# A change to a kernel

A Trainium2 kernel in raw Bass. Each change is traced through the code before it is run; then its result is given, and at the end why.

## The inputs

From the reference program:

~~~python
kernel_name = 'mk_seq_preln_d2_jaxref_r8_2b0eb3'
~~~

The reference program's inputs, by name, type and shape:

~~~text
L0_attn_x: float32 [4, 1024, 128]
L0_attn_ln1_g: float32 [128]
L0_attn_ln1_b: float32 [128]
L0_attn_Wq: float32 [128, 1024]
L0_attn_bq: float32 [1024]
L0_attn_Wk: float32 [128, 1024]
L0_attn_bk: float32 [1024]
L0_attn_Wv: float32 [128, 1024]
L0_attn_bv: float32 [1024]
L0_attn_Wg: float32 [128, 1024]
L0_attn_bg: float32 [1024]
L0_attn_decay_logit: float32 [16]
L0_attn_Wo: float32 [1024, 128]
L0_attn_bo: float32 [128]
L0_attn_ln2_g: float32 [128]
L0_attn_ln2_b: float32 [128]
L0_attn_W1: float32 [128, 512]
L0_attn_b1: float32 [512]
L0_attn_W2: float32 [512, 128]
L0_attn_b2: float32 [128]
L0_ffn_Wg: float32 [128, 16]
L0_ffn_bg: float32 [16]
L0_ffn_bias: float32 [16]
L0_ffn_W1: float32 [16, 128, 256]
L0_ffn_b1: float32 [16, 256]
L0_ffn_W2: float32 [16, 256, 128]
L0_ffn_b2: float32 [16, 128]
L1_attn_Wq: float32 [128, 128]
L1_attn_bq: float32 [128]
L1_attn_Wk: float32 [128, 128]
L1_attn_bk: float32 [128]
L1_attn_Wv: float32 [128, 128]
L1_attn_bv: float32 [128]
L1_attn_Wo: float32 [128, 128]
L1_attn_bo: float32 [128]
L1_ffn_Wq: float32 [128, 128]
L1_ffn_bq: float32 [128]
L1_ffn_Wk: float32 [128, 128]
L1_ffn_bk: float32 [128]
L1_ffn_Wv: float32 [128, 128]
L1_ffn_bv: float32 [128]
L1_ffn_Wo: float32 [128, 128]
L1_ffn_bo: float32 [128]
L1_ffn_Wg: float32 [128, 8]
L1_ffn_bg: float32 [8]
L1_ffn_W1: float32 [8, 128, 512]
L1_ffn_b1: float32 [8, 512]
L1_ffn_W2: float32 [8, 512, 128]
L1_ffn_b2: float32 [8, 128]
L1_ffn_g1: float32 [128]
L1_ffn_be1: float32 [128]
L1_ffn_g2: float32 [128]
L1_ffn_be2: float32 [128]
~~~

## The kernel

This version passes the check below. Parts that the changes do not touch are left out, as marked.

~~~python
import numpy as np
import concourse.bass as bass
from concourse import mybir
from contextlib import ExitStack, contextmanager
F32 = mybir.dt.float32
F32R = mybir.dt.float32r
U32 = mybir.dt.uint32
ALU = mybir.AluOpType
ACT = mybir.ActivationFunctionType
AX = mybir.AxisListType
B, L, D = 4, 1024, 128
P = 128
NT = L // P
HALF = 512
NH = L // HALF
TPH = HALF // P
CH = 16 * 64 // P
FF = 512 // P
HEADS, DH = 16, 8
GH = 4
NG = HEADS // GH
GR = GH * DH
# ... lines 23 to 29 stand in the diff
COLS, at = {}, 0
for name, n in (("ln1_g", 1), ("ln1_b", 1), ("bq", CH), ("bk", CH), ("bv", CH), ("bg", CH), ("decay", CH),
                ("ln2_g", 1), ("ln2_b", 1), ("b1", FF),
                ("att0_bq", 1), ("att0_bk", 1), ("att0_bqr", 1), ("att0_bkr", 1),
                ("att1_bq", 1), ("att1_bk", 1), ("att1_bqr", 1), ("att1_bkr", 1)):
    COLS[name] = (at, at + n)
    at += n
NCOLS = at
ROWS = {name: i for i, name in enumerate(("bo", "b2", "att0_bv", "att0_bo", "att1_bv", "att1_bo",
                                          "g1", "be1", "g2", "be2"))}
GATES = {name: i for i, name in enumerate(("moe0_bg", "moe0_bias", "moe1_bg"))}
FIRST_LOADS = 12
INV = 8
# ... lines 43 to 51 left out
def stage(nc, *names):
    with ExitStack() as ctx:
        sems = [ctx.enter_context(nc.semaphore(n)) for n in names]
# ... lines 55 to 57 left out
        first = 0
        for n in range(1, len(numbers) + 1):
            if n == len(numbers) or numbers[n] != numbers[n - 1] + 1:
                nc.gpsimd.sem_clear(range(numbers[first], numbers[n - 1] + 1))
                first = n
        nc.all_engine_barrier()
def chain(eng, sem):
    done = [0]
    def link(ins):
        done[0] += 1
        ins.then_inc(sem, 1)
        eng.wait_ge(sem, done[0])
    return link
NORM = ("step", "var_ready", "std_ready", "tile_ready", "turned", "y_copied")
def norm_vector(dve, t, sems, src, dst, twice=None, row_gain=None, row_shift=None):
    step, var_ready, std_ready, tile_ready = sems[:4]
    link = chain(dve, step)
    ways = 1 if twice is None else 2
    var, std, rstd, tmp = (t[k][:, 0:ways, :] for k in ("var", "std", "rstd", "tmp"))
    for i in range(NT):
        last = dve.bn_stats(t["stats"][:, i, :], src[:, i, :])
    link(last)
    for i in range(NT):
        last = dve.bn_aggr(t["mv"][:, i, :], t["stats"][:, i, :])
    link(last)
    last = dve.tensor_scalar(t["var"][:, 0, :], t["mv"][:, :, 1], EPS, None, ALU.add)
    if twice is not None:
        last = dve.tensor_scalar(t["var"][:, 1, :], t["mv"][:, :, 1], 1 + EPS, EPS * EPS, ALU.mult, ALU.add)
# ... lines 86 to 92 left out
    for way, to in ((1, twice), (0, dst)):
        if to is None:
            continue
        for i in range(NT):
            last = dve.tensor_scalar(to[:, i, :], src[:, i, :], t["mv"][:, i, 0:1], t["rstd"][:, way, i:i + 1],
# ... lines 98 to 104 left out
def norm_scalar_root(act, t, sems, ways=1):
    act.wait_ge(sems[1], 1)
    act.activation(t["std"][:, 0:ways, :], t["var"][:, 0:ways, :], ACT.Sqrt).then_inc(sems[2], 1)
def norm_scalar_copy(act, t, sems, dst_t, gain=None, shift=None, bank0=0):
    turned, y_copied = sems[4:6]
    for h in range(NH):
        act.wait_ge(turned, TPH * (h + 1))
        out, bank = dst_t[:, h * HALF:(h + 1) * HALF], t["psum"][:, bank0 + h, :]
        if gain is None:
            act.activation(out, bank, ACT.Copy).then_inc(y_copied, 1)
        else:
            act.activation(out, bank, ACT.Identity, scale=gain, bias=shift).then_inc(y_copied, 1)
def norm_tensor(pe, t, sems, dst, bank0=0):
    for i in range(NT):
        pe.wait_ge(sems[3], i + 1)
        pe.transpose(t["psum"][:, bank0 + i // TPH, (i % TPH) * P:(i % TPH + 1) * P], dst[:, i, :],
                     t["ident"][:, :]).then_inc(sems[4], 1)
def split_inputs(act, t, sems, high):
    for h in range(NH):
        act.wait_ge(sems[5], h + 1)
        s = slice(h * HALF, (h + 1) * HALF)
        act.activation(t["y_high"][:, s], t["y_f"][:, s], ACT.Copy).then_inc(high, 1)
def take_low_inputs(dve, t, high):
    for h in range(NH):
# ... lines 129 to 134 stand in the diff
        def _(sp):
            sp.wait_ge(t["first_loaded"], 16 * (FIRST_LOADS - 4))
        @block.vector
        def _(dve):
            norm_vector(dve, t, sems, t["x"](), t["xn"], twice=t["yn"])
            for i in range(4):
                dve.wait_ge(w_high, i + 1)
                dve.tensor_tensor(w.low[:, i, :], t["ffh"][:, i, :], w.high[:, i, :].bitcast(F32),
                                  ALU.subtract)
            take_low_inputs(dve, t, high)
        @block.scalar
        def _(act):
            norm_scalar_root(act, t, sems, 2)
            act.wait_ge(t["weights_loaded"], 16 * 4)
            for i in range(4):
                act.activation(w.high[:, i, :], t["ffh"][:, i, :], ACT.Copy).then_inc(w_high, 1)
            norm_scalar_copy(act, t, sems, t["y_f"], t["col"]("ln1_g"), t["col"]("ln1_b"))
            split_inputs(act, t, sems, high)
        @block.tensor
        def _(pe):
            norm_tensor(pe, t, sems, t["yn"])
def recurrence(nc, t, w):
    units = [(c, h) for c in range(CH) for h in range(NH)]
    NB, LAG, BANKS = 3, 2, 6
    psum, col = t["psum"], t["col"]
    with stage(nc, *NORM, "proj_done", "act_used", "dve_used", "scanned", "gated", "out_done", "x_added", "x_summed") as \
            (block, *sems, proj_done, act_used, dve_used, scanned, gated, out_done, x_added, x_summed):
        @block.tensor
        def _(pe):
            def project(u):
                c, h = units[u]
                for i, m in enumerate((2, 1, 3, 0)):
# ... lines 167 to 170 left out
                    for k, (a, y) in enumerate(((w.high, "y_high"), (w.high, "y_low"), (w.low, "y_high"))):
                        last = pe.matmul(psum[:, n % BANKS, :], a[:, m, c * P:(c + 1) * P],
                                         t[y][:, h * HALF:(h + 1) * HALF], start=(k == 0), stop=(k == 2))
                    last.then_inc(proj_done, 1)
            def output(u):
                c, h = units[u]
                pe.wait_ge(gated, u + 1)
                for i in range(TPH):
                    last = pe.matmul(psum[:, BANKS + h, i * P:(i + 1) * P], t["gated"][:, u % NB, i * P:(i + 1) * P],
# ... lines 180 to 187 left out
            norm_tensor(pe, t, sems, t["xn"])
# ... lines 189 to 202 left out
            norm_scalar_copy(act, t, sems, t["y_t"], col("ln2_g"), col("ln2_b"))
# ... lines 204 to 226 left out
                dve.scalar_tensor_tensor(t["x2"][:, s, :], psum[:, BANKS + h, :].rearrange("p (a d) -> p a d", d=D),
                                         64 ** -0.5, t["x2"][:, s, :], ALU.mult, ALU.add).then_inc(x_summed, 1)
            dve.wait_ge(x_summed, NH)
            norm_vector(dve, t, sems, t["x2"], t["xn"])
        @block.gpsimd
        def _(pool):
            pool.tensor_tensor(t["x2"][:, :, :], t["xn"][:, :, :], t["row"]("bo"), ALU.add).then_inc(x_added, 1)
            for u in range(len(units)):
                pool.wait_ge(scanned, u + 1)
                pool.wait_ge(dve_used, 2 * u + 2)
                if u >= NB:
                    pool.wait_ge(out_done, u - NB + 1)
                pool.tensor_tensor(t["gated"][:, u % NB, :], t["state"][:, u % 2, :], t["qg"][:, u % 2, :],
                                   ALU.mult).then_inc(gated, 1)
def feed_forward(nc, t, w):
    psum, col = t["psum"], t["col"]
# ... lines 243 to 271 left out
        def _(pool):
            link = chain(pool, x_step)
            link(pool.tensor_tensor(t["x"](), t["x"](), t["x2"][:, :, :], ALU.add))
            link(pool.tensor_tensor(t["x"](), t["x"](), t["row"]("b2"), ALU.add))
# ... lines 276 to 286 left out
    lg, mx, ix, sel, wt, tmp = (t[k] for k in ("lg", "mx8", "ix8", "sel", "wt", "tmp2"))
# ... lines 288 to 296 left out
        last = dve.max(mx[:, i, :], lg[:, i, :])
    link(last)
    for i in range(B * NT):
        last = dve.max_index(ix[:, i, :], mx[:, i, :], lg[:, i, :])
# ... lines 301 to 313 left out
    psum, T, TE = t["psum"], B * NT, B * NT * E
    lg, sel, oh0, oh1, both, pos, cnt, upto = (t[k] for k in ("lg", "sel", "oh0", "oh1", "both", "pos", "cnt", "upto"))
    per, end, base = t["per"], t["end"], t["base"]
# ... lines 317 to 321 left out
        def _(act):
            act.wait_ge(to_exp, 1)
            if layer:
                act.activation(lg[:, :, :], lg[:, :, :], ACT.Exp).then_inc(exped, 1)
            else:
                act.activation(t["tmp2"][:, :, 1], t["tmp2"][:, :, 0], ACT.Exp).then_inc(exped, 1)
        @block.tensor
        def _(pe):
            pe.wait_ge(both_ready, 1)
            both_flat = both[:, :, :].rearrange("p t e -> p (t e)")
            pe.matmul(psum[:, 0, 0:TE], t["before"][:, :], both_flat, start=True, stop=True)
            pe.matmul(psum[:, 1, 0:TE], t["ones"][:, :], both_flat, start=True, stop=True).then_inc(counted, 1)
# ... lines 334 to 371 left out
    psum, T = t["psum"], B * NT
    sel, hi, lo, G = t["sel"], t["hi"], t["lo"], INV
# ... lines 374 to 396 left out
        def _(pe):
            for n in range(pairs):
                if n % G == 0:
                    pe.wait_ge(lo_ready, n // G + 1)
                pe.wait_ge(hi_ready, n + 1)
                last = pe.matmul(psum[:, 2, 0:tiles], t["lo_hot"][:, (n // G) % 2, n % G, :],
                                 t["hi_hot"][:, n % (2 * G), 0:tiles], start=(n == 0), stop=(n == pairs - 1))
                last.then_inc(used, 1)
def expert_tiles(nc, t, tiles, F, func):
    psum, W1, W2, B1 = t["psum"], 0, F * P, 2 * F * P
    B2 = B1 + F
    NX, NST = PLACES, 3
    with stage(nc, "staged", "turned", "x_ready", "hidden", "activated", "y_done", "y_ready",
# ... lines 410 to 415 left out
        def _(pool):
            for i in range(tiles):
                if i >= NX:
                    pool.wait_ge(turned, i - NX + 1)
                pool.indirect_dma_start(t["x_in"][:, i % NX, :], None, t["n_rows"],
                                        bass.IndirectOffsetOnAxis(ap=t["token_of"][:, i:i + 1], axis=0))\
                    .then_inc(gathered[i % NX], 16)
        @block.sync
        def _(sp):
            for i in range(tiles):
                sp.wait_ge(y_ready, i + 1)
                sp.dma_start(t["answers"][i * P:(i + 1) * P, :], t["y_out"][:, i % NX, :]).then_inc(stored[i % NX], 16)
            for i in range(tiles - NX, tiles):
                sp.wait_ge(stored[i % NX], 16 * (i // NX + 1))
        @block.tensor
        def _(pe):
            def turn(i):
                pe.wait_ge(gathered[i % NX], gathers[i % NX] + 16 * (i // NX + 1))
                if i >= 2:
                    pe.wait_ge(x_ready, i - 1)
                pe.transpose(psum[:, i % 2, 0:P], t["x_in"][:, i % NX, :], t["ident"][:, :]).then_inc(turned, 1)
# ... lines 437 to 463 left out
        def _(act):
            for i in range(tiles):
                act.wait_ge(hidden, i + 1)
                if i >= 2:
                    act.wait_ge(y_done, i - 1)
                for f in range(F):
                    act.activation(t["hid"][:, i % 2, f, :], psum[:, 2 + i % 2, f * P:(f + 1) * P], func,
                                   bias=t["stage"][:, i % NST, B1 + f:B1 + f + 1]).then_inc(activated, 1)
# ... lines 472 to 488 left out
                dve.tensor_copy(t["stage"][:, i % NST, :], t["ew"][:, bass.ds(e, 1), :]
                                .rearrange("p a c -> p (a c)")).then_inc(staged, 1)
# ... lines 491 to 493 left out
                    x_copy(i)
                if i >= 2:
                    y_copy(i - 2)
                if i + 1 < tiles:
                    stage_weights(i + 1)
def fetch(pool, t, b):
    for i in range(NT):
# ... lines 501 to 519 stand in the diff
        def _(sp):
            sp.wait_ge(sems[3], NT)
            sp.dma_start(t["n_rows"][bass.ds(b * L, L), :].rearrange("(i p) d -> p i d", p=P),
                         t["xn"][:, :, :]).then_inc(stored, 16)
            sp.wait_ge(stored, 16)
        if layer == 1:
            @block.gpsimd
            def _(pool):
                pool.wait_ge(sems[3], NT)
                pool.tensor_copy(t["n_view"](), t["xn"][:, :, :])
        @block.scalar
        def _(act):
            norm_scalar_root(act, t, sems)
            norm_scalar_copy(act, t, sems, t["y_t"])
        @block.tensor
        def _(pe):
            norm_tensor(pe, t, sems, t["xn"])
            for i in range(NT):
                pe.wait_ge(sems[5], i // TPH + 1)
                last = pe.matmul(t["psum"][:, 2, i * E:(i + 1) * E], t["y_t"][:, i * P:(i + 1) * P],
                                 w.gate[layer][:, 0:E], start=True, stop=True)
            last.then_inc(done, 1)
        @block.vector
        def _(dve):
            norm_vector(dve, t, sems, src, t["xn"], row_gain=row_gain, row_shift=row_shift)
            v = t["lg"][:, bass.ds(b * NT, NT), :]
            dve.wait_ge(done, 1)
            dve.tensor_tensor(v, t["psum"][:, 2, 0:NT * E].rearrange("p (t e) -> p t e", e=E),
                              t["grow"](f"moe{layer}_bg", E), ALU.add).then_inc(logit_step, 1)
            if layer == 0:
                dve.wait_ge(logit_step, 1)
# ... lines 551 to 557 stand in the diff
                sp.wait_ge(added, h + 1)
                sp.dma_start(t["out_v"][b, :, h * TPH:(h + 1) * TPH, :], x(h * TPH, TPH))\
                    .then_inc(t["out_stored"], 16)
        @block.gpsimd
# ... lines 562 to 670 stand in the diff
S_BANK, NS = 0, 3
M_BANK, NM = 3, 4
O_BANK = 7
STEPS = NH * NT
LEAD = 24
QUARTER = HALF // 2
UH = UN // NH
WARM = 8
GROUPS = B * NG
def fill_plan():
    plan = [[] for _ in range(GROUPS * STEPS + 8)]
    first = [("max", *divmod(u, UN), k) for u in range(LEAD) for k in range(2)]
# ... lines 683 to 686 left out
    for g in range(GROUPS):
# ... lines 688 to 692 left out
        if g % NG == NG - 1:
            s = STEPS * (g + 1)
            plan[s + 3] += [("turn_o", g // NG, h, 0) for h in range(NH)]
            plan[s + 5] += [("project", g // NG, h, 0) for h in range(NH)]
    return first, plan
def attention(nc, t, w, layer, a):
    psum = t["psum"]
    first, plan = fill_plan()
    fills = first + [f for at in plan for f in at]
    number = {f: n for n, f in enumerate(fills)}
    by_act = [f[0] == "turn_o" for f in fills]
    nsteps = GROUPS * STEPS
    heads = ((2, 0), (3, 1))
    units = [j for _ in range(NT) for step in range(2) for j in heads[step]]
# ... lines 707 to 724 stand in the diff
                    sp.dma_start(a["ks"][r, n, j % KM, :].bitcast(F32), t["parts"][b, 1, h0 + j, :, :])\
                        .then_inc(loaded[n], 16)
            def store_maxima(g, h):
                sp.wait_ge(turned, NH * g + h + 1)
                r = ROWS_QK - 1
                sp.dma_start(a["qs"][r:P:GR, g % NKF, h * HALF:(h + 1) * HALF].bitcast(F32)
                             .rearrange("r (i c) -> r i c", c=P), a["m_row"][:, h, :].bitcast(F32)).then_inc(row[h], 16)
# ... lines 732 to 739 left out
        def _(pe):
# ... lines 741 to 749 left out
            def fill(f):
                kind, g, u, k = f
# ... lines 752 to 766 left out
                elif kind == "turn_out":
                    pe.wait_ge(out_copied, NH * g + u + 1)
                    for i in range(TPH):
                        last = pe.transpose(psum[:, bank, i * P:(i + 1) * P], a["o_raw"][:, u, i * P:(i + 1) * P],
# ... lines 771 to 795 left out
            def weigh(s, part):
# ... lines 797 to 803 left out
                for j in range(GH):
                    last = pe.matmul(psum[GR * j:GR * j + VW, O_BANK, q],
# ... lines 806 to 839 left out
        def _(act):
            def copy_out(g, h):
                act.wait_ge(weighed, STEPS * g + NT * (h + 1))
                if g:
                    act.wait_ge(filled, number["turn_out", g - 1, h, 0] + 1)
                act.activation(a["o_raw"][:, h, :], psum[:, O_BANK, :], ACT.Copy).then_inc(out_copied, 1)
            def copy_o(b):
                for h in range(NH):
                    act.wait_ge(filled, number["turn_o", b, h, 0] + 1)
# ... lines 849 to 855 stand in the diff
                    if j == 0 and s >= NP // GH:
                        act.wait_ge(weighed, s - NP // GH + 1)
                    act.wait_ge(scored, n + 1)
                    act.activation(a["p"][:, n % NP, :], psum[:, S_BANK + n % NS, :], ACT.Exp, scale=DH ** -0.5)\
                        .then_inc(exped, 1)
                    if j == 2 and s and s % NT == 0:
                        copy_out((s - 1) // STEPS, (s - 1) % STEPS // NT)
                if s % (NG * STEPS) == 3 and s > STEPS:
                    copy_o(s // (NG * STEPS) - 1)
            copy_out(GROUPS - 1, NH - 1)
            copy_o(B - 1)
        @block.vector
        def _(dve):
            recips = 0
            for n, (kind, g, u, k) in enumerate(fills):
# ... lines 871 to 874 left out
                if kind == "max":
                    i, j = place(u)
                    c = UH * (i // TPH) + TPH * j + i % TPH
                    dve.tensor_reduce(a["mh"][:, g % 2, c, k:k + 1], psum[:, bank, :], AX.X, ALU.max).then_inc(used, 1)
                    if (u % UH, k) == (UH - 1, 1):
                        h = u // UH
                        dve.wait_ge(used, n + 1 - sum(by_act[:n + 1]))
                        dve.tensor_reduce(a["mx"][:, g % 2, UH * h:UH * (h + 1)], a["mh"][:, g % 2, UH * h:UH * (h + 1), :],
                                          AX.X, ALU.max).then_inc(merged, 1)
                elif kind == "turn_max":
                    if g:
                        dve.wait_ge(row[u], 16 * g)
                    dve.tensor_copy(a["m_row"][:, u, :], psum[0:UH, bank, 0:P]).then_inc(turned, 1)
                    dve.wait_ge(turned, NH * g + u + 1)
                    dve.sem_inc(used, 1)
                elif kind == "turn_out":
                    out = psum[:, bank, :].rearrange("p (i j c) -> p i j c", i=TPH, j=GH)
                    recips += 1
                    dve.reciprocal(a["rs"][:, recips % 2, :, :], out[:, :, :, DH]).then_inc(recip, 1)
                    dve.wait_ge(recip, recips)
                    o = a["o"][:, u * TPH:(u + 1) * TPH, (g % NG) * GR:(g % NG + 1) * GR]\
                        .rearrange("p i (j c) -> p i j c", c=DH)
                    dve.tensor_tensor(o, out[:, :, :, 0:DH],
# ... lines 898 to 903 stand in the diff
    pass
def build(nc, x_in, cols_in, rows_in, gates_in, ident_in, cos_in, sin_in, w0_in, wo_in, w1_in, w2_in,
          att_in, gate_in, consts_in, moe0_in, moe1_in, out):
    with ExitStack() as ctx:
        names = {}
        def sb(name, shape, dt=F32, where=ctx):
            names[name] = names.get(name, 0) + 1
            return where.enter_context(nc.sbuf_tensor(f"{name}_{names[name]}", shape, dt))
        t = {}
        t["psum"] = ctx.enter_context(nc.psum_tensor("psum", [P, 8, HALF], F32))
        for name in ("xn", "x2"):
            t[name] = sb(name, [P, NT, D])
        x_all, n_all = sb("x_all", [P, B * NT, D]), sb("n_all", [P, B * NT, D])
        t["y_t"] = sb("y_t", [P, L])
        cols, rows, gates = sb("cols", [P, NCOLS]), sb("rows", [P, len(ROWS), D]), sb("gates", [P, len(GATES), 16])
        t["rows"] = rows
        t["ident"] = sb("ident", [P, P])
        t["parts"] = nc.dram_tensor("qk_parts", [B, 2, HEADS, ROWS_QK, L], F32).ap()
        t["moe_loaded"] = ctx.enter_context(nc.semaphore("moe_loaded"))
        t["weights_loaded"] = ctx.enter_context(nc.semaphore("weights_loaded"))
        t["first_loaded"] = ctx.enter_context(nc.semaphore("first_loaded"))
        t["decay"] = sb("decay", [P, CH])
        t["stats"], t["mv"] = sb("stats", [P, NT, 6]), sb("mv", [P, NT, 2])
        for name in ("var", "std", "rstd", "tmp"):
            t[name] = sb(name, [P, 2, NT])
        t["col"] = lambda name, i=0: cols[:, COLS[name][0] + i:COLS[name][0] + i + 1]
        t["row"] = lambda name: rows[:, ROWS[name]:ROWS[name] + 1, :].to_broadcast([P, NT, D])
        t["grow"] = lambda name, E: gates[:, GATES[name]:GATES[name] + 1, 0:E].to_broadcast([P, NT, E])
        w = Weights()
        att = sb("att", [P, 2, 6, P])
# ... lines 934 to 947 stand in the diff
        with stage(nc, "loaded") as (block, loaded):
            @block.sync
            def _(sp):
                for to, of in ((x_all[:, 0:NT, :], x_v[:, 0:NT, :]), (cols[:, :], cols_in), (t["ident"][:, :], ident_in)):
                    sp.dma_start(to, of).then_inc(loaded, 16)
                sp.wait_ge(loaded, 48)
            @block.scalar
            def _(act):
                act.wait_ge(loaded, 48)
                lo, hi = COLS["decay"]
                act.activation(t["decay"][:, :], cols[:, lo:hi], ACT.Sigmoid)
# ... lines 959 to 988 left out
        def mixture(layer, E, F, func, tiles, prepare):
            W, T = 2 * F * P + F + D, B * NT
            with ExitStack() as scope:
# ... lines 992 to 1005 left out
                t["stage"] = sb("stage", [P, 3, W], where=scope)
                t["hi"], t["lo"] = sb("hi", [P, T, 2], where=scope), sb("lo", [P, T, 2], where=scope)
# ... lines 1008 to 1017 left out
                for eng in (nc.vector, nc.tensor, nc.gpsimd):
                    eng.wait_ge(t["moe_loaded"], 32 * (layer + 1))
                route(nc, t, layer, E, tiles)
                invert(nc, t, tiles)
                expert_tiles(nc, t, tiles, F, func)
        def fetch_first(scope):
            t["back"] = sb("back", [P, 2, NT, 2, D], where=scope)
            t["mixed"] = sb("mixed", [P, NT, D], where=scope)
            with stage(nc) as (block,):
# ... lines 1027 to 1083 stand in the diff
                lambda b: gate_logits(nc, t, w, 1, b, 8, t["n_view"](), t["row"]("g1"), t["row"]("be1")))
        experts.close()
        with ExitStack() as scope:
            fetch_first(scope)
            for b in range(B):
                t["x"], t["n_view"] = view(x_all, b), view(n_all, b)
                finish(nc, t, b)
            nc.sync.wait_ge(t["out_stored"], 16 * NH * B)
def layout(i):
# ... lines 1093 to 1111 left out
    rows = {"bo": "L0_attn_bo", "b2": "L0_attn_b2", "att0_bv": "L1_attn_bv", "att0_bo": "L1_attn_bo",
            "att1_bv": "L1_ffn_bv", "att1_bo": "L1_ffn_bo", "g1": "L1_ffn_g1", "be1": "L1_ffn_be1",
            "g2": "L1_ffn_g2", "be2": "L1_ffn_be2"}
    row = np.stack([i[rows[n]] for n in ROWS])
# ... lines 1116 to 1120 left out
    att = []
    for wq, wk, wv, wo in ((i["L1_attn_Wq"].T, i["L1_attn_Wk"].T, i["L1_attn_Wv"].T, i["L1_attn_Wo"].T),
                           (i["L1_ffn_Wq"], i["L1_ffn_Wk"], i["L1_ffn_Wv"], i["L1_ffn_Wo"])):
# ... lines 1124 to 1158 left out
~~~

## The check

Each version is built for the chip and then run in the instruction-level simulator with its race detector on. The run must end, and the outputs must be finite and agree with the reference within bounds. A version can fail by a data race, a semaphore race, a deadlock, NaN or inf, wrong values, a read of memory that it has not written, or a refusal by the build. The simulator fills memory that was never written with NaN and refuses most reads of bytes that still belong to an earlier tile.

## Change 1, to the kernel above

~~~diff
--- before.py
+++ after.py
@@ -23,7 +23,7 @@
 VE = DH + 1
 VW = 32
 ROWS_QK = 3 * DH + 1
-PART_STORES = 6
+PAIRS = 3
 KT = 64
 KM = KT // GR
 EPS = 1e-5
@@ -129,6 +129,25 @@
         dve.wait_ge(high, h + 1)
         s = slice(h * HALF, (h + 1) * HALF)
         dve.tensor_tensor(t["y_low"][:, s], t["y_f"][:, s], t["y_high"][:, s].bitcast(F32), ALU.subtract)
+def norm_steps(dve, t, link, sems, nth, src, dst):
+    var_ready, std_ready, tile_ready = sems
+    var, std, rstd, tmp = (t[k][:, 0:1, :] for k in ("var", "std", "rstd", "tmp"))
+    for i in range(NT):
+        last = dve.bn_stats(t["stats"][:, i, :], src[:, i, :])
+    link(last)
+    for i in range(NT):
+        last = dve.bn_aggr(t["mv"][:, i, :], t["stats"][:, i, :])
+    link(last)
+    dve.tensor_scalar(t["var"][:, 0, :], t["mv"][:, :, 1], EPS, None, ALU.add).then_inc(var_ready, 1)
+    dve.wait_ge(std_ready, nth + 1)
+    link(dve.reciprocal(rstd, std))
+    link(dve.tensor_tensor(tmp, rstd, rstd, ALU.mult))
+    link(dve.tensor_tensor(tmp, tmp, var, ALU.mult))
+    link(dve.tensor_scalar(tmp, tmp, -0.5, 1.5, ALU.mult, ALU.add))
+    link(dve.tensor_tensor(rstd, rstd, tmp, ALU.mult))
+    for i in range(NT):
+        dve.tensor_scalar(dst[:, i, :], src[:, i, :], t["mv"][:, i, 0:1], t["rstd"][:, 0, i:i + 1],
+                          ALU.subtract, ALU.mult).then_inc(tile_ready, 1)
 def recurrence_start(nc, t, w):
     with stage(nc, *NORM, "high", "w_high") as (block, *sems, high, w_high):
         @block.sync
@@ -501,19 +520,18 @@
         for k in range(2):
             pool.indirect_dma_start(t["back"][:, b % 2, i, k, :], None, t["answers"],
                                     bass.IndirectOffsetOnAxis(ap=t["slot_of"][:, b * NT + i, k:k + 1], axis=0))\
-                .then_inc(t["fetched"], 16)
-            t["fetches"] += 16
-def combine(dve, t, b, copied, mixed, out, base):
-    dve.tensor_copy(t["w_now"][:, :, :], t["wt"][:, bass.ds(b * NT, NT), :]).then_inc(copied, 1)
-    dve.wait_ge(copied, 1)
+                .then_inc(t["fetched"][b % 2], 16)
+def wait_for_fetch(eng, t, layer, b):
+    eng.wait_ge(t["fetched"][b % 2], 16 * 2 * NT * (B // 2 * layer + b // 2 + 1))
+def combine(dve, t, b, mixed, out, base, done=0):
     for i in range(NT):
-        dve.scalar_tensor_tensor(t["mixed"][:, i, :], t["back"][:, b % 2, i, 0, :], t["w_now"][:, i, 0:1],
+        dve.scalar_tensor_tensor(t["mixed"][:, i, :], t["back"][:, b % 2, i, 0, :], t["wt"][:, b * NT + i, 0:1],
                                  base(i, 1).rearrange("p a d -> p (a d)"), ALU.mult, ALU.add).then_inc(mixed, 1)
     for i in range(NT):
-        dve.wait_ge(mixed, i + 1)
+        dve.wait_ge(mixed, done + i + 1)
         dve.scalar_tensor_tensor(out(i, 1).rearrange("p a d -> p (a d)"), t["back"][:, b % 2, i, 1, :],
-                                 t["w_now"][:, i, 1:2], t["mixed"][:, i, :], ALU.mult, ALU.add).then_inc(mixed, 1)
-    dve.wait_ge(mixed, 2 * NT)
+                                 t["wt"][:, b * NT + i, 1:2], t["mixed"][:, i, :], ALU.mult, ALU.add).then_inc(mixed, 1)
+    dve.wait_ge(mixed, done + 2 * NT)
 def gate_logits(nc, t, w, layer, b, E, src, row_gain=None, row_shift=None):
     with stage(nc, *NORM, "done", "logit_step", "stored") as (block, *sems, done, logit_step, stored):
         @block.sync
@@ -551,7 +569,7 @@
                 dve.tensor_tensor(v, v, t["grow"]("moe0_bias", E), ALU.add)
 def finish(nc, t, b):
     xn, x2, x = t["xn"], t["x2"], t["x"]
-    with stage(nc, *NORM, "copied", "mixed", "added") as (block, *sems, copied, mixed, added):
+    with stage(nc, *NORM, "mixed", "added") as (block, *sems, mixed, added):
         @block.sync
         def _(sp):
             for h in range(NH):
@@ -562,109 +580,169 @@
         def _(pool):
             if b + 1 < B:
                 fetch(pool, t, b + 1)
-                pool.wait_ge(t["fetched"], t["fetches"])
+                wait_for_fetch(pool, t, 1, b + 1)
         @block.scalar
         def _(act):
             norm_scalar_root(act, t, sems)
         @block.vector
         def _(dve):
-            combine(dve, t, b, copied, mixed, lambda i, n: xn[:, i:i + n, :], t["n_view"])
+            combine(dve, t, b, mixed, lambda i, n: xn[:, i:i + n, :], t["n_view"])
             norm_vector(dve, t, sems, xn, x2, row_gain=t["row"]("g2"), row_shift=t["row"]("be2"))
             dve.wait_ge(sems[3], NT)
             for h in range(NH):
                 dve.tensor_tensor(x(h * TPH, TPH), x(h * TPH, TPH), x2[:, h * TPH:(h + 1) * TPH, :],
                                   ALU.add).then_inc(added, 1)
-def attention_inputs(nc, t, w, layer, a, b):
+def wait_for_pair(eng, t, layer, pair):
+    uses = len(range(pair % PAIRS, 2 * B, PAIRS))
+    eng.wait_ge(t["pair_stored"][pair % PAIRS], 48 * (layer * uses + pair // PAIRS + 1))
+def attention_inputs(nc, t, w, layer, a):
     psum, col = t["psum"], t["col"]
     wq, wk, wqr, wkr, wv, wo = w.att[layer]
-    jobs = [(k, h) for k in range(2) for h in range(NH)]
-    with stage(nc, *NORM, "proj_done", "rot_used", "summed", "high", "low", "v_done", "rot_a", "copied", "mixed") as \
-            (block, *sems, proj_done, rot_used, summed, high, low, v_done, rot_a, copied, mixed):
-        stored, before = t["parts_stored"], PART_STORES * 16 * (B * layer + b)
+    jobs = [(b, k, h) for b in range(B) for k in range(2) for h in range(NH)]
+    JB = 2 * NH
+    T_BANK, V_BANK = 6, 4
+    with stage(nc, "loaded", "row_set", "rows_stored", "mixed", "step", "var_ready", "std_ready", "tile_ready", "turned",
+               "y_copied", "proj_done", "rot_a", "rot_used", "summed", "high", "low", "v_done", "v_used") as \
+            (block, loaded, row_set, rows_stored, mixed, step, var_ready, std_ready, tile_ready, turned,
+             y_copied, proj_done, rot_a, rot_used, summed, high, low, v_done, v_used):
         @block.sync
         def _(sp):
-            for k, (first, second, third) in enumerate((("qh", "qh", "ql"), ("kh", "kl", "kh"))):
-                for i, part in enumerate((first, second, third)):
-                    sp.wait_ge(low if part in ("ql", "kl") else high, NH * (k + 1))
-                    sp.dma_start(t["parts"][b, k, :, i * DH:(i + 1) * DH, :],
-                                 a[part][:, :].bitcast(F32)).then_inc(stored, 16)
+            sp.dma_start(t["cos"][:, :], a["cos_in"]).then_inc(loaded, 16)
+            sp.dma_start(t["sin"][:, :], a["sin_in"]).then_inc(loaded, 16)
+            if layer == 0:
+                sp.wait_ge(row_set, 2)
+                for b in range(B):
+                    for k, name in enumerate(("ra", "rb")):
+                        sp.dma_start(t["parts"][b, k, :, ROWS_QK - 1, :].rearrange("h (a c) -> h a c", a=2),
+                                     a[name][0:HEADS, :, :]).then_inc(rows_stored, 16)
+            for b in range(B):
+                for k in range(2):
+                    pair = 2 * b + k
+                    for i, kind in enumerate((("hi", "hi", "lo"), ("hi", "lo", "hi"))[k]):
+                        sp.wait_ge(high if kind == "hi" else low, NH * (pair + 1))
+                        sp.dma_start(t["parts"][b, k, :, i * DH:(i + 1) * DH, :],
+                                     a[kind][:, pair % PAIRS, :].bitcast(F32)).then_inc(t["pair_stored"][pair % PAIRS], 16)
         @block.tensor
         def _(pe):
-            norm_tensor(pe, t, sems, t["xn"], 6)
-            for n, (k, h) in enumerate(jobs):
-                if n >= 2:
-                    pe.wait_ge(rot_used, n - 1)
-                pe.wait_ge(sems[5], h + 1)
-                for i, m in enumerate(((wq, wqr), (wk, wkr))[k]):
-                    pe.matmul(psum[:, 2 * (n % 2) + i, :], m, t["y_t"][:, h * HALF:(h + 1) * HALF],
-                              start=True, stop=True).then_inc(proj_done, 1)
-            for i in range(NT):
-                last = pe.matmul(psum[:, 4 + i // TPH, (i % TPH) * P:(i % TPH + 1) * P], t["y_t"][:, i * P:(i + 1) * P],
-                                 wv, start=True, stop=True)
-                if i % TPH == TPH - 1:
-                    last.then_inc(v_done, 1)
+            def turn(b):
+                for i in range(NT):
+                    if b and i % TPH == 0:
+                        pe.wait_ge(y_copied, NH * (b - 1) + i // TPH + 1)
+                    pe.wait_ge(tile_ready, NT * b + i + 1)
+                    pe.transpose(psum[:, T_BANK + i // TPH, (i % TPH) * P:(i % TPH + 1) * P], a["norm"][b](i, 1)
+                                 .rearrange("p a d -> p (a d)"), t["ident"][:, :]).then_inc(turned, 1)
+            def project(b):
+                y = a["y"][b % 2]
+                for n in range(JB * b, JB * (b + 1)):
+                    _, k, h = jobs[n]
+                    if n >= 2:
+                        pe.wait_ge(rot_used, n - 1)
+                    pe.wait_ge(y_copied, NH * b + h + 1)
+                    for i, m in enumerate(((wq, wqr), (wk, wkr))[k]):
+                        pe.matmul(psum[:, 2 * (n % 2) + i, :], m, y[:, h * HALF:(h + 1) * HALF],
+                                  start=True, stop=True).then_inc(proj_done, 1)
+                for i in range(NT):
+                    h = i // TPH
+                    if b and i % TPH == 0:
+                        pe.wait_ge(v_used, NH * (b - 1) + h + 1)
+                    last = pe.matmul(psum[:, V_BANK + h, (i % TPH) * P:(i % TPH + 1) * P], y[:, i * P:(i + 1) * P],
+                                     wv, start=True, stop=True)
+                    if i % TPH == TPH - 1:
+                        last.then_inc(v_done, 1)
+            for b in range(B):
+                turn(b)
+                project(b)
         @block.vector
         def _(dve):
+            link = chain(dve, step)
+            def norm(b):
+                if layer == 0:
+                    wait_for_fetch(dve, t, 0, b)
+                    combine(dve, t, b, mixed, a["x"][b], a["x"][b], 2 * NT * b)
+                norm_steps(dve, t, link, (var_ready, std_ready, tile_ready), b, a["x"][b](), a["norm"][b]())
+            def rotate(b):
+                for n in range(JB * b, JB * (b + 1)):
+                    _, k, h = jobs[n]
+                    s = slice(h * HALF, (h + 1) * HALF)
+                    name = "qk"[k]
+                    dve.wait_ge(proj_done, 2 * n + 1)
+                    if n >= 2:
+                        dve.wait_ge(summed, n - 1)
+                        dve.wait_ge(low, n - 1)
+                    dve.scalar_tensor_tensor(a["ra"][:, n % 2, :], psum[:, 2 * (n % 2), :], col(f"att{layer}_b{name}"),
+                                             t["cos"][:, s], ALU.add, ALU.mult).then_inc(rot_a, 1)
+                    dve.wait_ge(proj_done, 2 * n + 2)
+                    dve.scalar_tensor_tensor(a["rb"][:, n % 2, :], psum[:, 2 * (n % 2) + 1, :],
+                                             col(f"att{layer}_b{name}r"), t["sin"][:, s],
+                                             ALU.add, ALU.mult).then_inc(rot_used, 1)
+                    dve.wait_ge(rot_a, n + 1)
+                    dve.wait_ge(rot_used, n + 1)
+                    dve.tensor_tensor(a["rot"][:, n % 2, :], a["ra"][:, n % 2, :], a["rb"][:, n % 2, :],
+                                      ALU.add).then_inc(summed, 1)
+                bias = t["rows"][:, ROWS[f"att{layer}_bv"]:ROWS[f"att{layer}_bv"] + 1, :].to_broadcast([P, TPH, D])
+                for h in range(NH):
+                    dve.wait_ge(v_done, NH * b + h + 1)
+                    dve.tensor_tensor(t["v_ext"][:, b * NT + h * TPH:b * NT + (h + 1) * TPH, 0:HEADS * VE]
+                                      .rearrange("p i (h c) -> p i h c", c=VE)[:, :, :, 0:DH],
+                                      psum[:, V_BANK + h, :].rearrange("p (i h d) -> p i h d", i=TPH, d=DH),
+                                      bias.rearrange("p i (h d) -> p i h d", d=DH), ALU.add).then_inc(v_used, 1)
             if layer == 0:
-                combine(dve, t, b, copied, mixed, t["x"], t["x"])
-            norm_vector(dve, t, sems, t["x"](), t["xn"])
-            for n, (k, h) in enumerate(jobs):
-                s = slice(h * HALF, (h + 1) * HALF)
-                name = "qk"[k]
-                dve.wait_ge(proj_done, 2 * n + 1)
-                if n >= 2:
-                    dve.wait_ge(summed, n - 1)
-                    dve.wait_ge(low, n - 1)
-                dve.scalar_tensor_tensor(a["ra"][:, n % 2, :], psum[:, 2 * (n % 2), :], col(f"att{layer}_b{name}"),
-                                         t["cos"][:, s], ALU.add, ALU.mult).then_inc(rot_a, 1)
-                dve.wait_ge(proj_done, 2 * n + 2)
-                dve.scalar_tensor_tensor(a["rb"][:, n % 2, :], psum[:, 2 * (n % 2) + 1, :],
-                                         col(f"att{layer}_b{name}r"), t["sin"][:, s],
-                                         ALU.add, ALU.mult).then_inc(rot_used, 1)
-                dve.wait_ge(rot_a, n + 1)
-                dve.wait_ge(rot_used, n + 1)
-                dve.tensor_tensor(a["rot"][:, n % 2, :], a["ra"][:, n % 2, :], a["rb"][:, n % 2, :],
-                                  ALU.add).then_inc(summed, 1)
-            for h in range(NH):
-                dve.wait_ge(v_done, h + 1)
-                bias = t["rows"][:, ROWS[f"att{layer}_bv"]:ROWS[f"att{layer}_bv"] + 1, :].to_broadcast([P, TPH, D])
-                dve.tensor_tensor(t["v_ext"][:, b * NT + h * TPH:b * NT + (h + 1) * TPH, 0:HEADS * VE]
-                                  .rearrange("p i (h c) -> p i h c", c=VE)[:, :, :, 0:DH],
-                                  psum[:, 4 + h, :].rearrange("p (i h d) -> p i h d", i=TPH, d=DH),
-                                  bias.rearrange("p i (h d) -> p i h d", d=DH), ALU.add)
+                dve.memset(a["ra"][0:HEADS, :, :], 0.0).then_inc(row_set, 1)
+                dve.memset(a["rb"][0:HEADS, :, :], -1.0).then_inc(row_set, 1)
+                dve.memset(t["v_ext"][:, :, :], 1.0)
+                dve.memset(a["qs"][:, :, :].bitcast(F32), 0.0)
+                dve.memset(a["ks"][:, :, :, :].bitcast(F32), 0.0)
+            norm(0)
+            dve.wait_ge(loaded, 32)
+            if layer == 0:
+                dve.wait_ge(rows_stored, 16 * 2 * B)
+            for b in range(B):
+                if b + 1 < B:
+                    norm(b + 1)
+                rotate(b)
         @block.gpsimd
         def _(pool):
-            def take_low(n):
-                k, h = jobs[n]
-                s = slice(h * HALF, (h + 1) * HALF)
-                hi, lo = ((a["qh"], a["ql"]), (a["kh"], a["kl"]))[k]
-                pool.wait_ge(high, n + 1)
-                if before:
-                    pool.wait_ge(stored, before)
-                pool.tensor_tensor(lo[:, s], a["rot"][:, n % 2, :], hi[:, s].bitcast(F32),
-                                  ALU.subtract).then_inc(low, 1)
-            if layer == 0 and b + 1 < B:
-                fetch(pool, t, b + 1)
-            if b == B - 1:
-                pool.memset(a["qs"][:, :, :].bitcast(F32), 0.0)
-                pool.memset(a["ks"][:, :, :, :].bitcast(F32), 0.0)
-            pool.wait_ge(sems[3], NT)
-            pool.tensor_tensor(t["sum"](), (t["x"]() if layer == 0 else t["xn"][:, :, :]),
-                               t["row"](f"att{layer}_bo"), ALU.add)
-            for n in range(len(jobs)):
-                take_low(n)
-            if layer == 0 and b + 1 < B:
-                pool.wait_ge(t["fetched"], t["fetches"])
+            def take_low(b):
+                for n in range(JB * b, JB * (b + 1)):
+                    _, k, h = jobs[n]
+                    s = slice(h * HALF, (h + 1) * HALF)
+                    pair = 2 * b + k
+                    pool.wait_ge(high, n + 1)
+                    pool.tensor_tensor(a["lo"][:, pair % PAIRS, s], a["rot"][:, n % 2, :],
+                                       a["hi"][:, pair % PAIRS, s].bitcast(F32), ALU.subtract).then_inc(low, 1)
+            if layer == 0:
+                for b in range(2):
+                    fetch(pool, t, b)
+            for b in range(B):
+                if layer == 0 and b + 2 < B:
+                    pool.wait_ge(mixed, 2 * NT * (b + 1))
+                    fetch(pool, t, b + 2)
+                take_low(b)
         @block.scalar
         def _(act):
-            norm_scalar_root(act, t, sems)
-            norm_scalar_copy(act, t, sems, t["y_t"], bank0=6)
-            for n, (k, h) in enumerate(jobs):
-                s = slice(h * HALF, (h + 1) * HALF)
-                act.wait_ge(summed, n + 1)
-                if before:
-                    act.wait_ge(stored, before)
-                act.activation((a["qh"], a["kh"])[k][:, s], a["rot"][:, n % 2, :], ACT.Copy).then_inc(high, 1)
+            def copy_turned(b):
+                act.wait_ge(var_ready, b + 1)
+                act.activation(t["std"][:, 0:1, :], t["var"][:, 0:1, :], ACT.Sqrt).then_inc(std_ready, 1)
+                if b >= 2:
+                    act.wait_ge(v_done, NH * (b - 1))
+                for h in range(NH):
+                    act.wait_ge(turned, NT * b + TPH * (h + 1))
+                    act.activation(a["y"][b % 2][:, h * HALF:(h + 1) * HALF], psum[:, T_BANK + h, :], ACT.Copy)\
+                        .then_inc(y_copied, 1)
+            def take_high(b):
+                for n in range(JB * b, JB * (b + 1)):
+                    _, k, h = jobs[n]
+                    pair = 2 * b + k
+                    act.wait_ge(summed, n + 1)
+                    if pair >= PAIRS:
+                        wait_for_pair(act, t, layer, pair - PAIRS)
+                    act.activation(a["hi"][:, pair % PAIRS, h * HALF:(h + 1) * HALF], a["rot"][:, n % 2, :], ACT.Copy)\
+                        .then_inc(high, 1)
+            copy_turned(0)
+            for b in range(B):
+                if b + 1 < B:
+                    copy_turned(b + 1)
+                take_high(b)
 UN = GH * NT
 NKF = 4
 NP = 3 * GH
@@ -707,18 +785,24 @@
     def place(u):
         return u // GH, units[u]
     with stage(nc, "loaded0", "loaded1", "loaded2", "loaded3", "row0", "row1", "filled", "used", "turned",
-               "merged", "scored", "exped", "weighed", "out_copied", "recip", "o_copied") as \
+               "merged", "summed", "scored", "exped", "weighed", "out_copied", "recip", "o_copied") as \
             (block, loaded0, loaded1, loaded2, loaded3, row0, row1, filled, used, turned,
-             merged, scored, exped, weighed, out_copied, recip, o_copied):
+             merged, summed, scored, exped, weighed, out_copied, recip, o_copied):
         loaded, row = (loaded0, loaded1, loaded2, loaded3), (row0, row1)
+        @block.gpsimd
+        def _(pool):
+            for b in range(B):
+                v = a["sum"][b]()
+                pool.tensor_tensor(v, v, t["row"](f"att{layer}_bo"), ALU.add).then_inc(summed, 1)
         @block.sync
         def _(sp):
             def load(g):
                 if g >= NKF:
                     sp.wait_ge(scored, GH * STEPS * (g - NKF + 1))
                 b, h0, n = g // NG, (g % NG) * GH, g % NKF
-                if b == B - 1:
-                    sp.wait_ge(t["parts_stored"], PART_STORES * 16 * B * (layer + 1))
+                if g % NG == 0:
+                    for k in range(2):
+                        wait_for_pair(sp, t, layer, 2 * b + k)
                 for j in range(GH):
                     r = slice(GR * j, GR * j + ROWS_QK)
                     sp.dma_start(a["qs"][r, n, :].bitcast(F32), t["parts"][b, 0, h0 + j, :, :]).then_inc(loaded[n], 16)
@@ -849,7 +933,8 @@
                     bank = M_BANK + number["turn_o", b, h, 0] % NM
                     act.activation(t["y_t"][:, h * HALF:(h + 1) * HALF], psum[:, bank, :], ACT.Copy)\
                         .then_inc(o_copied, 1)
-            act.wait_ge(t["parts_stored"], PART_STORES * 16 * B * (layer + 1))
+            for pair in range(2 * B - PAIRS, 2 * B):
+                wait_for_pair(act, t, layer, pair)
             for s in range(nsteps):
                 for j in range(GH):
                     n = GH * s + j
@@ -898,6 +983,7 @@
                                       a["rs"][:, recips % 2, :, :].unsqueeze(3).to_broadcast([P, TPH, GH, DH]),
                                       ALU.mult).then_inc(used, 1)
                 else:
+                    dve.wait_ge(summed, g + 1)
                     v = a["sum"][g](u * TPH, TPH)
                     dve.tensor_tensor(v, psum[:, bank, :].rearrange("p (a d) -> p a d", d=D), v, ALU.add).then_inc(used, 1)
 class Weights:
@@ -934,14 +1020,15 @@
         w.att = [[att[:, i, k, :] for k in range(6)] for i in range(2)]
         gate_w = sb("gate_w", [P, 2, 16])
         w.gate = [gate_w[:, i, :] for i in range(2)]
-        t["wt"], t["w_now"] = sb("wt", [P, B * NT, 2]), sb("w_now", [P, NT, 2])
+        t["wt"] = sb("wt", [P, B * NT, 2])
         t["n_rows"] = nc.dram_tensor("n_rows", [B * L, D], F32).ap()
         t["answers"] = nc.dram_tensor("answers", [SLOT_TILES * P, D], F32).ap()
         t["slot_of"] = sb("slot_of", [P, B * NT, 2], U32)
-        t["parts_stored"], t["out_stored"] = (ctx.enter_context(nc.semaphore(n)) for n in ("parts_stored", "out_stored"))
+        t["out_stored"] = ctx.enter_context(nc.semaphore("out_stored"))
+        t["pair_stored"] = [ctx.enter_context(nc.semaphore(f"pair_stored{i}")) for i in range(PAIRS)]
         t["gathered"] = [ctx.enter_context(nc.semaphore(f"gathered{i}")) for i in range(PLACES)]
         t["gathers"] = [0] * PLACES
-        t["fetched"], t["fetches"] = ctx.enter_context(nc.semaphore("fetched")), 0
+        t["fetched"] = [ctx.enter_context(nc.semaphore(f"fetched{i}")) for i in range(2)]
         def view(tiles, b):
             return lambda i=0, n=NT: tiles[:, bass.ds(b * NT + i, n), :]
         x_v = x_in.rearrange("b (i p) d -> p (b i) d", p=P)
@@ -1027,57 +1114,37 @@
                 @block.gpsimd
                 def _(pool):
                     fetch(pool, t, 0)
-                    pool.wait_ge(t["fetched"], t["fetches"])
+                    wait_for_fetch(pool, t, 1, 0)
         mixture(0, 16, 2, ACT.Relu, 80, lambda b: gate_logits(nc, t, w, 0, b, 16, t["x"]()))
         experts.close()
-        for layer in range(2):
-            with ExitStack() as scope:
-                a = {}
-                t["v_ext"] = sb("v_ext", [P, B * NT, HEADS * VE + VW - VE], where=scope)
-                a["qs"] = sb("qs", [P, NKF, L], F32R, where=scope)
-                a["ks"] = sb("ks", [P, NKF, KM, L], F32R, where=scope)
-                a["mx"] = sb("mx", [P, 2, UN], where=scope)
-                a["mh"] = sb("mh", [P, 2, UN, 2], where=scope)
-                a["m_row"] = sb("m_row", [UH, NH, P], F32R, where=scope)
-                a["rs"] = sb("rs", [P, 2, TPH, GH], where=scope)
-                target = (x_all, n_all)[layer]
+        with ExitStack() as both:
+            a = {"cos_in": cos_in, "sin_in": sin_in}
+            t["v_ext"] = sb("v_ext", [P, B * NT, HEADS * VE + VW - VE], where=both)
+            a["qs"] = sb("qs", [P, NKF, L], F32R, where=both)
+            a["ks"] = sb("ks", [P, NKF, KM, L], F32R, where=both)
+            a["mx"] = sb("mx", [P, 2, UN], where=both)
+            a["mh"] = sb("mh", [P, 2, UN, 2], where=both)
+            a["m_row"] = sb("m_row", [UH, NH, P], F32R, where=both)
+            a["rs"] = sb("rs", [P, 2, TPH, GH], where=both)
+            a["x"], a["norm"] = [view(x_all, b) for b in range(B)], [view(n_all, b) for b in range(B)]
+            a["o"] = t["x2"]
+            for layer in range(2):
+                a["sum"] = (a["x"], a["norm"])[layer]
                 with ExitStack() as inner:
                     t["cos"], t["sin"] = sb("cos", [P, L], where=inner), sb("sin", [P, L], where=inner)
-                    for name in ("qh", "ql", "kh", "kl"):
-                        a[name] = sb(name, [P, L], F32R, where=inner)
+                    for name in ("hi", "lo"):
+                        a[name] = sb(name, [P, PAIRS, L], F32R, where=inner)
                     for name in ("ra", "rb", "rot"):
                         a[name] = sb(name, [P, 2, HALF], where=inner)
-                    with stage(nc, "loaded", "row_set", "rows_stored") as (block, loaded, row_set, rows_stored):
-                        @block.sync
-                        def _(sp):
-                            sp.dma_start(t["cos"][:, :], cos_in).then_inc(loaded, 16)
-                            sp.dma_start(t["sin"][:, :], sin_in).then_inc(loaded, 16)
-                            if layer == 0:
-                                sp.wait_ge(row_set, 2)
-                                for b in range(B):
-                                    for k, name in enumerate(("ra", "rb")):
-                                        sp.dma_start(t["parts"][b, k, :, ROWS_QK - 1, :].rearrange("h (a c) -> h a c", a=2),
-                                                     a[name][0:HEADS, :, :]).then_inc(rows_stored, 16)
-                                sp.wait_ge(rows_stored, 16 * 2 * B)
-                            sp.wait_ge(loaded, 32)
-                        if layer == 0:
-                            @block.vector
-                            def _(dve):
-                                dve.memset(a["ra"][0:HEADS, :, :], 0.0).then_inc(row_set, 1)
-                                dve.memset(a["rb"][0:HEADS, :, :], -1.0).then_inc(row_set, 1)
-                        @block.gpsimd
-                        def _(pool):
-                            pool.memset(t["v_ext"][:, :, :], 1.0)
+                    a["y"] = (t["y_t"], sb("y_b", [P, L], where=inner))
                     if layer == 0:
-                        fetch_first(inner)
-                    for b in range(B):
-                        t["x"], t["sum"] = view(x_all, b), view(target, b)
-                        attention_inputs(nc, t, w, layer, a, b)
-                a["p"] = sb("p", [P, NP, HALF], where=scope)
-                a["o_raw"] = sb("o_raw", [P, NH, HALF], where=scope)
-                a["o"] = t["x2"]
-                a["sum"] = [view(target, b) for b in range(B)]
-                attention(nc, t, w, layer, a)
+                        t["back"] = sb("back", [P, 2, NT, 2, D], where=inner)
+                        t["mixed"] = t["x2"]
+                    attention_inputs(nc, t, w, layer, a)
+                with ExitStack() as scope:
+                    a["p"] = sb("p", [P, NP, HALF], where=scope)
+                    a["o_raw"] = sb("o_raw", [P, NH, HALF], where=scope)
+                    attention(nc, t, w, layer, a)
         room_for_experts(8, 4)
         load_experts(1)
         mixture(1, 8, 4, ACT.Gelu, 72,
~~~

### Trace

1. The hunks, in order.
- Constants: `PART_STORES` gives way to `PAIRS = 3`.
- New `norm_steps`: `stats`, `mv`, `var`, `std`, `rstd`, `tmp`, with counts cumulative over batches.
- `fetch` / `wait_for_fetch` / `combine`: two `fetched` semaphores, `wt` read directly, an offset `done` on `mixed`.
- `finish`: `copied` dropped, new fetch wait.
- `attention_inputs`: one stage for four batches. Banks 0-3 project, 4-5 V, 6-7 transposes; `hi`/`lo` have three slots, `y` two; memsets move to DVE.
- `attention`: Pool adds the bias row into `a["sum"]`, new `summed`, pair waits on SP and ACT.
- `build`: `w_now` gone, new semaphores, scope `both` around both layers, `y_b` added, `mixed` aliases `x2`, `fetch_first` only before `finish`.

2. Names. The new stage lists 18 names and unpacks 18 after `block`. In `attention`, `summed` sits after `merged` in both lists. The printed uses of `t["fetches"]`, `parts_stored` and `w_now` are all replaced. Closed.

3. `norm_steps`, b=0 then b=1. Can `bn_aggr` of b=1 overwrite `mv` while the b=0 `tensor_scalar`s read it? `link(last)` on the b=1 `bn_stats` stands between, and the Trainium skill says VectorE's queue is strict FIFO, so that completion follows the older ops. `var` is rewritten after `dve.wait_ge(std_ready, nth + 1)` of the previous batch, so ACT has read it. ACT rewrites `std` only after `var_ready` 2, which follows the linked `reciprocal`. The read of `var` in `tmp * var` is ordered through `var_ready` and `std_ready`. The DVE read-after-write warning (scalar operands stale without a semaphore) is met: `mv` and `rstd` are both linked. Closed.

4. `combine`. For b=1, `done` = 16; the first loop takes `mixed` to 24 and the second waits 17..24, then the end waits 32. Scalar operands come from `wt[:, b*NT+i, 0:1]`, a legal [P,1] operand written in the routing stage. `bn_stats` reads x after that final wait. `x2` as `mixed` has no other user in this stage.

5. Fetch counts. One batch is 16 DMAs, 256 counts. Layer 0: b=0 waits 256 on semaphore 0, b=2 waits 512; b=1 and b=3 likewise on semaphore 1. Could b=2's increments satisfy b=0's wait? Pool issues b=2 only after `pool.wait_ge(mixed, 16)`, after DVE passed the wait for 256. The same line protects `back[0]`. In `finish`, layer 1 b=0 waits 256*(2+0+1)=768, from 512 plus 256. Closed.

6. PE against ACT. Banks 6/7: `turn(1)` waits `y_copied` 1, then 2; `turn(3)` waits 5, 6. ACT waits `turned` 8b+4, 8b+8. Slot `y[0]` is rewritten at b=2 after `v_done` 2, set by the last V matmul of b=0; matmuls complete in program order, so the projections of b=0 have also read it. At b=3 the wait is 4. V banks 4/5 at b=1 wait `v_used` 1 and 2, incremented by the DVE reads. Project banks 0-3: job n waits `rot_used` n-1, the read of job n-2; the `ra` read of the sibling bank precedes it on DVE. Every matmul here is a lone `start=True` group, so cleared bits harm nothing.

7. Deadlock, b=0? ACT runs `copy_turned(0)`, `copy_turned(1)`, `take_high(0)`. `copy_turned(1)` needs `turn(1)`, after all of `project(0)`; job 3 needs `rot_used` 2. DVE does norm(1), then jobs 0 and 1 of `rotate(0)`, whose low wait starts only at `n >= 2`. So PE finishes, ACT copies, and `high` 1 releases job 2 through `low` 1.
Middle trip: norm(2) needs `std_ready` 3, after `take_high(0)`, which needs `summed` 4 only. Fetch 2 is issued before `take_low(0)`. `project(1)` job 7 needs `rot_used` 6; jobs 4 and 5 need `low` 3 and 4, both from batch 0. V needs `v_used` 1, 2 from `rotate(0)`. Then `turn(2)` and `copy_turned(2)` proceed. norm(3) needs fetch 3, issued at Pool b=1 after `mixed` 32, already reached by norm(1). At b=3 no further turn precedes `take_high(3)`. No cycle.

8. `rot` and `ra`. Job n waits `summed` n-1 and `low` n-1, so ACT and Pool have read `rot` of job n-2. Four jobs per batch keeps the parity. First use in layer 0 comes after `dve.wait_ge(rows_stored, 128)`, eight DMAs of 16, so the row constants have left `ra`/`rb`. `cos`/`sin` are covered by `loaded` 32.

9. `hi`/`lo` slots. Pair 3 reuses slot 0 after `wait_for_pair` of pair 0: 48 in layer 0, three DMAs, one of them the `lo` store. Pool's `lo` write follows `high`, hence that wait. Pair 7 waits for pair 4, residue 1: 96. Uses are 3, 3, 2 for residues 0, 1, 2, so layer 1 pair 2 waits 48*(2+0+1)=144, above the 96 left. Might partial increments of different pairs mix, as the skill warns for DMAs sharing a semaphore? Pair p+3 is stored only after ACT saw pair p's full count, so no.

10. Into `attention`. SP waits for pairs 2b and 2b+1 at `g % NG == 0`, before reading that batch of `parts`; the constant row was confirmed by `rows_stored`. `p` and `o_raw` take memory of the inner scope; the printed write of each is ACT's, after pairs 5, 6, 7, and `take_high` covered 0 to 4. Layer 1 starts after SP has waited for all eight pairs and after a stage end.

11. Memsets only in layer 0: does layer 1 still have zeros and ones? `v_ext`, `qs`, `ks` now live in `both`. Loads and stores touch rows 32j..32j+24 in the same slots, and V writes only columns 0:DH of each head, so untouched bytes persist. The maxima row 24 of `qs` is reloaded by `load`. Zero and one fills are plain F32 memsets, legal on DVE.

12. The sum. Layer 0: the norm is taken from x into `a["norm"]`, then Pool adds the bias row to x in place. Layer 1: target is `n_all`, which holds the norm, as `xn + bo` did. DVE's project branch carries the batch in g, `("project", g // NG, h, 0)`, and waits `summed` g+1; Pool afterwards touches only later batches. No other printed Pool block stands in `attention`.

13. Space, layer 0 peak. Printed persistent tiles come to about 58 KiB; `both` about 71 KiB (`ks` 32, `v_ext` 21, `qs` 16, small ones 2); inner: cos/sin 8, hi/lo 24, ra/rb/rot 12, y_b 4, back 16, so 64 KiB. About 193 of roughly 208 KiB. Any persistent tiles in omitted lines are not visible, but by this count the margin is about 15 KiB and net growth is near 8 KiB.

14. Weighing. No fault was met. The riskiest access is ACT's write of `hi[:, pair % PAIRS]` while stores of the earlier pair may run; `wait_for_pair(act, t, layer, pair - PAIRS)` closes it. Next is the ACT/PE/DVE ring at the start of batch 0, opened by `if n >= 2`. The remaining doubt lies in omitted lines. The forecast is a pass.

Verdict before the run: it passes the check (chance of passing: 86 in 100).

### Result

The version passed the check. It also gave the right result on a Trainium2 chip.

## Why change 1 passed

A near version failed with a semaphore race:

~~~text
SemaphoreRace: DVE (I-5732) waits for semaphore $115 fetched >= 256, which can be met by Pool (I-6149) (incremented it to 16), Pool (I-6152) (incremented it to 32), Pool (I-6155) (incremented it to 48), Pool (I-6158) (incremented it to 64), Pool (I-6161) (incremented it to 80), Pool (I-6164) (incremented it to 96), Pool (I-6167) (incremented it to 112), Pool (I-6170) (incremented it to 128), Pool (I-6173) (incremented it to 144), Pool (I-6176) (incremented it to 160), Pool (I-6179) (incremented it to 176), Pool (I-6182) (incremented it to 192), Pool (I-6185) (incremented it to 208), Pool (I-6188) (incremented it to 224), Pool (I-6191) (incremented it to 240), Pool (I-6194) (incremented it to [cut]
~~~

From that version to this one:

~~~diff
--- before.py
+++ after.py
@@ -521,6 +521,7 @@
             pool.indirect_dma_start(t["back"][:, b % 2, i, k, :], None, t["answers"],
                                     bass.IndirectOffsetOnAxis(ap=t["slot_of"][:, b * NT + i, k:k + 1], axis=0))\
-                .then_inc(t["fetched"], 16)
-            t["fetches"] += 16
+                .then_inc(t["fetched"][b % 2], 16)
+def wait_for_fetch(eng, t, layer, b):
+    eng.wait_ge(t["fetched"][b % 2], 16 * 2 * NT * (B // 2 * layer + b // 2 + 1))
 def combine(dve, t, b, mixed, out, base, done=0):
     for i in range(NT):
@@ -580,5 +581,5 @@
             if b + 1 < B:
                 fetch(pool, t, b + 1)
-                pool.wait_ge(t["fetched"], t["fetches"])
+                wait_for_fetch(pool, t, 1, b + 1)
         @block.scalar
         def _(act):
@@ -657,5 +658,5 @@
             def norm(b):
                 if layer == 0:
-                    dve.wait_ge(t["fetched"], t["fetches"] + 16 * 2 * NT * (b + 1))
+                    wait_for_fetch(dve, t, 0, b)
                     combine(dve, t, b, mixed, a["x"][b], a["x"][b], 2 * NT * b)
                 norm_steps(dve, t, link, (var_ready, std_ready, tile_ready), b, a["x"][b](), a["norm"][b]())
@@ -1028,5 +1029,5 @@
         t["gathered"] = [ctx.enter_context(nc.semaphore(f"gathered{i}")) for i in range(PLACES)]
         t["gathers"] = [0] * PLACES
-        t["fetched"], t["fetches"] = ctx.enter_context(nc.semaphore("fetched")), 0
+        t["fetched"] = [ctx.enter_context(nc.semaphore(f"fetched{i}")) for i in range(2)]
         def view(tiles, b):
             return lambda i=0, n=NT: tiles[:, bass.ds(b * NT + i, n), :]
@@ -1114,5 +1115,5 @@
                 def _(pool):
                     fetch(pool, t, 0)
-                    pool.wait_ge(t["fetched"], t["fetches"])
+                    wait_for_fetch(pool, t, 1, 0)
         mixture(0, 16, 2, ACT.Relu, 80, lambda b: gate_logits(nc, t, w, 0, b, 16, t["x"]()))
         experts.close()
~~~

Layer 0 now keeps two batches of gathers in flight: Pool runs `for b in range(2): fetch(pool, t, b)` before DVE combines batch 0. A batch is 16 indirect DMAs of 16 counts, 256 in all.

In the near version both batches raised one `fetched`, and DVE waited for 256 (`t["fetches"] + 16 * 2 * NT * (b + 1)`, with b = 0). The message names that wait, DVE (I-5732), and Pool increments from I-6149 on. Its list is cut, so it is only likely that gathers of batch 1 stand among the rest.

The rule comes from the Trainium skill's DMA page: the 16 SDMA engines finish independently, and with two DMAs in flight on one semaphore, early completions of the later can fill the earlier one's count. 256 then does not prove that `back[0]` has landed.

`.then_inc(t["fetched"][b % 2], 16)` gives each slot its own semaphore. Batch 2 shares semaphore 0 but is issued only after `pool.wait_ge(mixed, 2 * NT * (b + 1))`, 16 for b = 0, which DVE reaches only past its wait for 256. So 256 means batch 0 whole, and 512 batches 0 and 2. Layer 1 goes on with 768. The same `mixed` wait keeps batch 2 from overwriting `back[0]` before it is read.

The trace in hindsight. The forecast was right. Step 5 decided it: it recounts 256, 512 and 768, asks whether batch 2 can meet the wait of batch 0, and closes that with the `mixed` wait. Batches 0 and 1, the overlap of the near version, it separates by putting b=1 and b=3 "on semaphore 1", without saying that one shared semaphore would fail. Step 14 ranks the `hi` slots and the ring of engines as riskiest and leaves out the fetches. Its doubt about omitted lines is settled by the pass, as is the space sum of step 13. Step 9 applies the same sharing rule correctly to `pair_stored`.

To carry over. When a change lets a second batch of DMAs start before the first is waited for, and the first is then waited for by its own count, check that each in-flight slot has its own semaphore, and that a slot's next batch is issued only after the consumer's wait for the full count, or after another wait that shows the full count has arrived.
